# A change to a kernel

A Trainium2 kernel in Tile for eight cores. Each change is traced through the code before it is run; then its result is given, and at the end why.

## The inputs

From the reference program:

~~~python
kernel_name = 'mk_conv_preact_d2_conv_nchw512_8a238e'
~~~

The reference program's inputs, by name, type and shape, before any split over the cores:

~~~text
x: bfloat16 [8, 512, 32, 32]
L0_conv_cv1_w: bfloat16 [512, 512, 1, 1]
L0_conv_cv1_bn: bfloat16 [4, 512]
L0_conv_cv2_w: bfloat16 [512, 1024, 1, 1]
L0_conv_cv2_bn: bfloat16 [4, 512]
L0_conv_m_cv1_w: bfloat16 [2, 256, 256, 3, 3]
L0_conv_m_cv1_bn: bfloat16 [2, 4, 256]
L0_conv_m_qkv_w: bfloat16 [2, 768, 256, 1, 1]
L0_conv_m_rw: bfloat16 [2, 1, 4, 64, 1, 32]
L0_conv_m_rh: bfloat16 [2, 1, 4, 64, 32, 1]
L0_conv_m_cv2_w: bfloat16 [2, 256, 256, 1, 1]
L0_conv_m_cv2_bn: bfloat16 [2, 4, 256]
L1_conv_conv: bfloat16 [512, 512, 1, 1]
L1_conv_S: bfloat16 [512, 16]
L1_conv_T: bfloat16 [512, 16]
~~~

## The kernel

This version passes the check below. Parts that the changes do not touch are left out, as marked.

~~~python
import functools
from contextlib import ExitStack
from concourse import mybir
from concourse.libnrt import (
    PhysicalAddress,
    get_dma_mask_from_physical,
    logical_to_physical_core_id,
)
BF = mybir.dt.bfloat16
F32 = mybir.dt.float32
ALU = mybir.AluOpType
ACTF = mybir.ActivationFunctionType
AX = mybir.AxisListType
ET = mybir.EngineType
ALL = [list(range(8))]
LIMIT = 60.0
QK2 = (LIMIT * 8.0) ** 2
ICR = [(0, 12), (12, 12), (24, 8)]
def input_shard_spec():
    return {
        "x": (("core_a", "core_b", "hbm"), None, None, None),
        "L0_conv_m_cv1_w": ("hbm", "core_a", "core_b", None, None),
        "L0_conv_m_qkv_w": ("hbm", "core_a", "core_b", None, None),
        "L0_conv_m_cv2_w": ("hbm", "core_a", "core_b", None, None),
        "L0_conv_cv2_w": (None, ("core_a", "core_b", "hbm"), None, None),
        "L1_conv_conv": (None, ("core_a", "core_b"), None, None),
        "L1_conv_S": (("core_a", "core_b"), None),
    }
@functools.cache
def _to_rank0(node_id_4):
    phys = [logical_to_physical_core_id(lg, node_id_4, trn_type="TRN2") for lg in range(128)]
    plan = {}
    for lg, ps in enumerate(phys):
        r = lg % 8
        pd = phys[lg - r]
        plan[ps] = (r, pd, get_dma_mask_from_physical(ps, pd) if r else 0)
    return tuple(plan[p] for p in range(128))
def kernel(tc, ins, outs):
    with tc.sbuf_pool(name="flag", bufs=1) as flag:
        safe = flag.tile([1, 1], mybir.dt.int32, name="all_safe")
        with ExitStack() as es:
            _Kernel(tc, ins, outs[0], es, safe).run()
        ok = tc.nc.values_load(safe[:], min_val=0, max_val=1)
        with tc.If(ok == 0):
            with ExitStack() as es:
                _Kernel(tc, ins, outs[0], es, None).run()
class _Kernel:
# ... lines 48 to 62 left out
    def ct(self, shape, dt, name, tag=None):
        return self.cst.tile(shape, dt, name=name, tag=tag or name)
    def ov(self, shape, dt, name):
        t = self.ovp.tile(shape, dt, name=name, offset=self.ov_at)
        n = mybir.dt.size(dt)
        for d in shape[1:]:
            n *= d
        self.ov_at += (n + 31) // 32 * 32
        return t
    def wt(self, shape, dt, name, **k):
        return self.wrk.tile(shape, dt, name=name, tag=k.pop("tag", name), **k)
    def loads(self):
        ct, ins, sp, act = self.ct, self.ins, self.sp, self.act
        self.x = [ct([128, 1024], BF, f"x{c}") for c in range(4)]
        xin = ins["x"][0].rearrange("(c p) h w -> c p (h w)", p=128)
# ... lines 78 to 88 left out
        def ld(c):
            sp.dma_start(out=self.x[c][:], in_=xin[c])
# ... lines 91 to 109 left out
    def constants(self):
        ct, pool, dve = self.ct, self.pool, self.dve
        self.identf = ct([128, 128], F32, "identf")
        self.ident = ct([128, 128], BF, "ident")
        pool.memset(self.identf[:], 1.0)
        pool.affine_select(out=self.identf[:], in_=self.identf[:], pattern=[[-1, 128]], base=0,
                           channel_multiplier=1, compare_op=ALU.is_equal, fill=0.0)
        pool.tensor_copy(self.ident[:], self.identf[:])
        self.gavg = ct([128, 128], F32, "gavg")
        pool.memset(self.gavg[:], 1.0 / 16.0)
        gv = self.gavg[:].rearrange("p (g s) -> p g s", s=16)
        pool.affine_select(out=gv, in_=gv, pattern=[[-16, 8], [0, 16]], base=0, channel_multiplier=1,
                           compare_op=ALU.is_ge, fill=0.0)
        pool.affine_select(out=gv, in_=gv, pattern=[[16, 8], [0, 16]], base=15, channel_multiplier=-1,
                           compare_op=ALU.is_ge, fill=0.0)
        self.onesf = ct([128, 128], F32, "onesf")
        pool.memset(self.onesf[:], 1.0)
        self.mhalf = ct([128, 4], F32, "mhalf")
        pool.memset(self.mhalf[:], -0.5)
        self.onesb = ct([128, 128], BF, "onesb")
        pool.memset(self.onesb[:], 1.0)
        self.heads = ct([128, 2], BF, "heads")
        pool.memset(self.heads[:], 0.0)
        pool.memset(self.heads[0:64, 0:1], 1.0)
        pool.memset(self.heads[64:128, 1:2], 1.0)
        self.nrm = ct([128, 2, 2, 2, 2], F32, "nrm")
        self.myok = ct([128, 4], F32, "myok")
        pool.memset(self.myok[:], 1.0)
        self.warm = ct([128, 512], BF, "warm")
        pool.memset(self.warm[:], 0.0)
    def constants2(self):
        ct, pool = self.ct, self.pool
        self.yp = [[ct([128, 34, 34], BF, f"yp{n}{k}") for k in range(2)] for n in range(3)]
        for n in range(3):
            for k in range(2):
                self.border(self.yp[n][k])
        self.v = ct([128, 8, 4, 65], BF, "v")
        pool.memset(self.v[:, :, :, 64:65], 1.0)
        self.iota = self.ov([128, 512], F32, "l_iota")
        pool.iota(self.iota[:], pattern=[[1, 512]], base=0, channel_multiplier=0, allow_small_or_imprecise_dtypes=True)
        self.own = ct([128, 4], F32, "l_own")
        pool.iota(self.own[:], pattern=[[128, 4]], base=0, channel_multiplier=1, allow_small_or_imprecise_dtypes=True)
    def border(self, y):
        self.pool.memset(y[:, 0:34:33, :], 0.0)
        self.pool.memset(y[:, 1:33, 0:34:33], 0.0)
    def warm_up(self, n):
        ps = self.psA.tile([128, 512], F32, name="pwu", tag="a0")
        for _ in range(n):
            self.pe.matmul(ps[:], lhsT=self.warm[:, 0:128], rhs=self.warm[:], start=True, stop=True)
    def rel_pos(self):
        self.rsum = [self.ct([128, 2, 1024], BF, f"rsum{n}") for n in range(2)]
        for n in range(2):
            for p in range(2):
                self.pool.tensor_tensor(self.rsum[n][:, p].rearrange("q (a b) -> q a b", b=32),
                                        self.rht[:, n, p, :].unsqueeze(2).to_broadcast([128, 32, 32]),
                                        self.rwt[:, n, p, :].unsqueeze(1).to_broadcast([128, 32, 32]), op=ALU.add)
    def bn_prep(self):
        ct, pe, dve, act = self.ct, self.pe, self.dve, self.act
        bnT = self.psM.tile([128, 64], BF, name="bnT", tag="m")
        pe.transpose(bnT[:], self.bnr[:], self.ident[0:64, 0:64])
        bn = ct([128, 64], F32, "bn")
        dve.tensor_copy(bn[:], bnT[:])
        self.bns = ct([128, 16], F32, "bns")
        self.bnb = ct([128, 16], F32, "bnb")
        self.hs = ct([128, 16], F32, "hs")
        self.hb = ct([128, 16], F32, "hb")
        var = ct([128, 16], F32, "bnv")
        bns, bnb = self.bns, self.bnb
        a = bn[:, 0:32].rearrange("p (s a t) -> p s a t", s=2, a=4)
        b = bn[:, 32:64].rearrange("p (s a t) -> p s a t", s=4, a=4)
        def v4(t):
            return t[:, 0:8].rearrange("p (s t) -> p s t", s=2), t[:, 8:16].rearrange("p (s t) -> p s t", s=4)
        va, vb = v4(var)
        dve.tensor_scalar_add(va, a[:, :, 3], 0.001)
        dve.tensor_scalar_add(vb, b[:, :, 3], 0.001)
        act.activation(var[:], var[:], ACTF.Sqrt)
        if True:
            dve.reciprocal(var[:], var[:])
            for src, (vv, ss, bb) in ((a, [v4(t)[0] for t in (var, bns, bnb)]), (b, [v4(t)[1] for t in (var, bns, bnb)])):
                dve.tensor_mul(ss, src[:, :, 0], vv)
                dve.tensor_mul(bb, src[:, :, 2], ss)
                dve.tensor_sub(bb, src[:, :, 1], bb)
            dve.tensor_scalar_mul(self.hs[:], bns[:], 0.5)
            dve.tensor_scalar_mul(self.hb[:], bnb[:], 0.5)
    def gn_coef(self, mom, k, name):
        dve, wt = self.dve, self.wt
        gp = self.psM.tile([128, k, 2], F32, name=f"gp{name}", tag="m")
        self.pe.matmul(gp[:].rearrange("p a b -> p (a b)"), lhsT=self.gavg[:], rhs=mom[:].rearrange("p a b -> p (a b)"),
                       start=True, stop=True)
        g = wt([128, k, 2], F32, f"g{name}")
        dve.tensor_copy(g[:], gp[:])
        v = wt([128, k], F32, f"v{name}")
        dve.tensor_mul(v[:], g[:, :, 0], g[:, :, 0])
        dve.tensor_sub(v[:], g[:, :, 1], v[:])
        dve.tensor_scalar(v[:], v[:], 0.0, 1e-5, op0=ALU.max, op1=ALU.add)
        rstd = wt([128, k], F32, f"rs{name}")
        if name == "n2":
            self.pool.tensor_tensor(rstd[:], v[:], self.mhalf[:, 0:k], op=ALU.pow)
        else:
            self.act.activation(v[:], v[:], ACTF.Sqrt)
            dve.reciprocal(rstd[:], v[:])
        nb = wt([128, k], F32, f"nb{name}")
        dve.scalar_tensor_tensor(nb[:], g[:, :, 0], -1.0, rstd[:], op0=ALU.mult, op1=ALU.mult)
        return rstd, nb
    def gn1(self):
        dve, act, wt = self.dve, self.act, self.wt
        mv = wt([128, 4, 2], F32, "mv1")
        scr = wt([128, 1024], BF, "scr1", bufs=1)
        sq = wt([128, 2], F32, "sq1")
        act.activation(scr[:], self.x[3][:], ACTF.Square, accum_out=sq[:, 1:2])
        act.activation(scr[:], self.x[3][:], ACTF.Identity, accum_out=sq[:, 0:1])
        for c in range(3):
            st = wt([128, 2, 6], F32, f"st{c}")
            for h in range(2):
                dve.bn_stats(st[:, h], self.x[c][:, h * 512:(h + 1) * 512])
            dve.bn_aggr(mv[:, c], st[:].rearrange("p a b -> p (a b)"))
        m2 = wt([128, 3], F32, "m21")
        dve.tensor_mul(m2[:], mv[:, 0:3, 0], mv[:, 0:3, 0])
        dve.tensor_scalar_mul(mv[:, 3], sq[:], 1.0 / 1024.0)
        dve.tensor_add(mv[:, 0:3, 1], mv[:, 0:3, 1], m2[:])
        src = self.mw1n[:].rearrange("p (i k) -> p i k", k=9)
        self.warm_up(4)
        self.transposes([src[:, :, k] for k in range(9)], self.sh1[:].rearrange("p (k o) -> p k o", o=128), [act])
        self.share(0, self.g1, self.sh1)
        self.transposes([self.w1n[:, ot, it * 128:(it + 1) * 128] for it in range(4) for ot in range(4)],
                        self.w1T[:].rearrange("p a b o -> p (a b) o"), [dve])
        rs, nb = self.gn_coef(mv, 4, "n1")
        self.warm_up(6)
        self.xn = [self.ct([128, 1024], BF, f"xn{c}") for c in range(4)]
        for c in range(4):
            if c == 3:
                act.activation(self.xn[c][:], self.x[c][:], ACTF.Identity, scale=rs[:, c:c + 1], bias=nb[:, c:c + 1])
            else:
                dve.tensor_scalar(self.xn[c][:], self.x[c][:], rs[:, c:c + 1], nb[:, c:c + 1], op0=ALU.mult, op1=ALU.add)
    def transposes(self, blocks, dst, engs):
        for n, s in enumerate(range(0, len(blocks), 8)):
            b = blocks[s:s + 8]
            pt = self.psM.tile([128, 8, 128], BF, name="pt", tag="m")
            for k, ap in enumerate(b):
                self.pe.transpose(pt[:, k], ap, self.ident[:])
            e = engs[n % len(engs)]
            (self.act.copy if e is self.act else e.tensor_copy)(dst[:, s:s + len(b)], pt[:, 0:len(b)])
    def share(self, k, dst, src):
        cc = self.cc
        inc = cc.remote_dma_broadcast_einops(dst[:], src[:], remote_sem=cc.sems[k], repeat="R p f -> S p R f")
        cc.wait_inc(cc.sems[k], inc, acquire=[dst[:]])
    def l1_prep(self):
        ct, dve, act, pe, wt = self.ct, self.dve, self.act, self.pe, self.wt
        iota, own = self.iota, self.own
        stt = self.stt
# ... lines 260 to 262 left out
        dve.tensor_tensor(e[:], stt[:], mx[:].unsqueeze(2).to_broadcast([128, 5, 16]), op=ALU.subtract)
        act.activation(e[:], e[:], ACTF.Exp)
        yield
        sm = ct([128, 5], F32, "l_sm")
        em = ct([128, 5], F32, "l_em")
        dve.tensor_reduce(sm[:], e[:], axis=AX.X, op=ALU.add)
        dve.tensor_reduce(em[:], e[:], axis=AX.X, op=ALU.max)
        gain = ct([128, 5], F32, "l_gain")
# ... lines 271 to 274 left out
        dve.scalar_tensor_tensor(eq[:], eq[:], -1024.0, iota[:, 0:16].unsqueeze(1).to_broadcast([128, 5, 16]),
                                 op0=ALU.mult, op1=ALU.add)
        idx = ct([128, 5], F32, "l_idx")
        dve.tensor_reduce(idx[:], eq[:], axis=AX.X, op=ALU.min)
        dve.tensor_scalar_add(idx[:], idx[:], 1024.0)
        def row_bcast(cols, nt, dt, idm, on, name):
            dg = wt([128, 4, 128], dt, "dg")
            for t in range(nt):
                dve.tensor_scalar_mul(dg[:, t], idm[:], cols[:, t:t + 1])
            yield
            ps = self.psM.tile([128, nt * 128], F32, name="prow", tag="m")
            for t in range(nt):
                pe.matmul(ps[:, t * 128:(t + 1) * 128], lhsT=on[:], rhs=dg[:, t], start=True, stop=True)
            r = self.ov([128, nt * 128], F32, f"l_row{name}")
            dve.tensor_copy(r[:], ps[:])
            return r
        srow = yield from row_bcast(idx[:, 0:1], 1, F32, self.identf, self.onesf, "s")
        trow = yield from row_bcast(idx[:, 1:5], 4, F32, self.identf, self.onesf, "t")
        dve.scalar_tensor_tensor(trow[:], trow[:], 512.0, iota[:], op0=ALU.mult, op1=ALU.add)
        key = ct([128, 4], F32, "l_key")
        dve.scalar_tensor_tensor(key[:], idx[:, 1:5], 512.0, own[:], op0=ALU.mult, op1=ALU.add)
        rk = ct([128, 4], F32, "l_rk")
        for t in range(4):
            scr = wt([128, 512], F32, "l_scr", tag="th", bufs=3)
            dve.tensor_scalar(scr[:], trow[:], key[:, t:t + 1], 0.0, op0=ALU.is_lt, op1=ALU.add, accum_out=rk[:, t:t + 1])
            yield
        rrow = yield from row_bcast(rk, 4, F32, self.identf, self.onesf, "r")
        rr = ct([128, 4], F32, "l_rr")
        for t in range(4):
            scr = wt([128, 512], F32, "l_scr2", tag="hh", bufs=3)
            dve.scalar_tensor_tensor(scr[:], iota[:], rk[:, t:t + 1], rrow[:], op0=ALU.is_equal, op1=ALU.mult,
                                     accum_out=rr[:, t:t + 1])
            yield
        wm = self.ov([128, 4, 128], BF, "l_wm")
        pm = self.ov([128, 4, 512], BF, "l_pm")
        for t in range(4):
            dve.scalar_tensor_tensor(wm[:, t], srow[:], idx[:, 1 + t:2 + t], self.wLn[:, t], op0=ALU.is_equal, op1=ALU.mult)
            dve.tensor_scalar(pm[:, t], iota[:], rr[:, t:t + 1], gain[:, 1 + t:2 + t], op0=ALU.is_equal, op1=ALU.mult)
            yield
        ps = self.psM.tile([128, 512], F32, name="pwl", tag="m")
        for t in range(4):
            pe.matmul(ps[:], lhsT=wm[:, t], rhs=pm[:, t], start=(t == 0), stop=(t == 3))
        dve.tensor_scalar_mul(self.sh3[:, 512:1024], ps[:], gain[:, 0:1])
        self.share(2, self.g3, self.sh3)
    def mw1(self, n, it, k, mt):
        return self.g1[:, mt * 4 + it * 2 + n, k * 128:(k + 1) * 128]
    def qkv(self, n, it, ot):
        return self.g2[:, (ot // 3) * 4 + it * 2 + n, (ot % 3) * 128:(ot % 3 + 1) * 128]
    def mw2(self, n, it, mt):
        return self.g2[:, mt * 4 + it * 2 + n, 384:512]
    def w2(self, it, mt):
        return self.g3[:, it, mt * 128:(mt + 1) * 128]
    def wL(self, it, mt):
        return self.g3[:, 2 * it, 512 + mt * 128:512 + (mt + 1) * 128]
    def silu_steps(self, ps, w, si, done):
        th = self.wt([128, 512], F32, "th", bufs=3)
        hh = self.wt([128, 512], F32, "hh", bufs=3)
        self.dve.tensor_scalar(hh[:, 0:w], ps, self.hs[:, si:si + 1], self.hb[:, si:si + 1], op0=ALU.mult, op1=ALU.add)
        yield
        self.act.activation(th[:, 0:w], hh[:, 0:w], ACTF.Tanh)
        yield
        done(th[:, 0:w], hh[:, 0:w])
    def silu(self, dst, ps, si):
        self.act.activation(dst, ps, ACTF.Silu, bias=self.bnb[:, si:si + 1], scale=self.bns[:, si:si + 1])
    def cv1(self, ot, h):
        ps = self.psM.tile([128, 512], F32, name="pc1", tag="m")
        for it in range(4):
            self.pe.matmul(ps[:], lhsT=self.w1T[:, it, ot], rhs=self.xn[it][:, h * 512:(h + 1) * 512],
                           start=(it == 0), stop=(it == 3))
        if ot >= 2:
            self.silu(self.yp[0][ot - 2][:, 1 + 16 * h:17 + 16 * h, 1:33], ps[:].rearrange("p (a b) -> p a b", b=32), ot)
        else:
            self.silu(self.t1[ot][:, h * 512:(h + 1) * 512], ps[:], ot)
    def conv(self, n, mt, r0, nr, tanh):
        y = self.yp[n]
        box = {}
        def mm(it, k):
            if "ps" not in box:
                box["ps"] = self.psM.tile([128, 512], F32, name="pcv", tag="m")
# ... lines 354 to 357 left out
            if it == 1 and k == 8:
                dst = self.z[n][mt][:, r0 * 32:(r0 + nr) * 32]
                if not tanh:
                    return self.silu(dst, ps, 8 + 2 * n + mt)
                return self.silu_steps(ps, nr * 32, 8 + 2 * n + mt, lambda th, hh: self.dve.scalar_tensor_tensor(
                    dst, th, 1.0, hh, op0=ALU.add, op1=ALU.mult))
        return [(nr * 32 / 1950, functools.partial(mm, it, k)) for it in range(2) for k in range(9)]
    def qk(self, n, p, h, which=(0, 1)):
        sl = slice(h * 512, (h + 1) * 512)
        for wh in which:
            ps = self.psM.tile([128, 512], F32, name="pqk", tag="m")
            for it in range(2):
                self.pe.matmul(ps[:], lhsT=self.qkv(n, it, 2 * wh + p), rhs=self.z[n][it][:, sl],
                               start=(it == 0), stop=(it == 1))
            if wh == 0:
                self.dve.tensor_copy(self.q[:, p, sl], ps[:])
            else:
                self.dve.tensor_add(self.k[:, p, sl], ps[:], self.rsum[n][:, p, sl])
    def vv(self, n, jp):
        ps = self.psM.tile([128, 2, 4, 64], F32, name="pv", tag="m")
        for jj in range(2):
            jt = 2 * jp + jj
            for half in range(2):
                for it in range(2):
                    self.pe.matmul(ps[:, jj, 2 * half:2 * half + 2].rearrange("p a b -> p (a b)"),
                                   lhsT=self.z[n][it][:, jt * 128:(jt + 1) * 128], rhs=self.qkv(n, it, 4 + half),
                                   start=(it == 0), stop=(it == 1))
        self.dve.tensor_copy(self.v[:, 2 * jp:2 * jp + 2, :, 0:64], ps[:])
    def cv2_rhs(self, it, c):
        r0, nr = ICR[c]
        if it < 2:
            return self.t1[it][:, r0 * 32:(r0 + nr) * 32]
        return self.yp[(it - 2) // 2][it % 2][:, 1 + r0:1 + r0 + nr, 1:33]
    def cv2_mm(self, ps, mt, it, c):
        self.pe.matmul(ps, lhsT=self.w2(it, mt), rhs=self.cv2_rhs(it, c), start=(it == 0), stop=(it == 7))
    def cv2(self, mt, c):
        box = {}
        w = ICR[c][1] * 32
        def mm(it):
            if it == 0:
                box["ps"] = self.psM.tile([128, 512], F32, name="pc2", tag="m")
            self.cv2_mm(box["ps"][:, 0:w], mt, it, c)
            if it == 7:
                return self.cv2_steps(box["ps"][:, 0:w], mt, c)
        return [(w / 1950, functools.partial(mm, it)) for it in range(8)]
    def cv2_part(self, mt, c):
        box = {}
        w = ICR[c][1] * 32
        sl = slice(ICR[c][0] * 32, ICR[c][0] * 32 + w)
        def mm(it):
            if it == 0:
                box["ps"] = self.psM.tile([128, 512], F32, name="pc2", tag="m")
            self.pe.matmul(box["ps"][:, 0:w], lhsT=self.w2(it, mt), rhs=self.cv2_rhs(it, c), start=(it == 0), stop=(it == 5))
            if it == 5:
                self.part[mt] = self.wt([128, 384], BF, f"part{mt}", bufs=1)
                self.dve.tensor_copy(self.part[mt][:, 0:w], box["ps"][:, 0:w])
        return [(w / 1950, functools.partial(mm, it)) for it in range(6)]
    def cv2_steps(self, ps, mt, c):
        def done(th, hh):
            sv = self.wt([128, 512], F32, "sv", bufs=4)
            self.dve.scalar_tensor_tensor(sv[:, 0:ps.shape[-1]], th, 1.0, hh, op0=ALU.add, op1=ALU.mult)
            self.x1_sum(mt, c, sv)
        yield from self.silu_steps(ps, ps.shape[-1], 4 + mt, done)
        yield
        self.x1_sq(mt, c)
    def x1_sum(self, mt, c, sv):
        r0, nr = ICR[c]
        sl = slice(r0 * 32, (r0 + nr) * 32)
        self.dve.scalar_tensor_tensor(self.x1[mt][:, sl], sv[:, 0:nr * 32], 1.0, self.x[mt][:, sl], op0=ALU.mult,
                                      op1=ALU.add, accum_out=self.sums[:, mt, 0, c:c + 1])
    def x1_sq(self, mt, c, dve=False):
        r0, nr = ICR[c]
        x1 = self.x1[mt][:, r0 * 32:(r0 + nr) * 32]
        scr = self.wt([128, 512], BF, "sqs")
        acc = self.sums[:, mt, 1, c:c + 1]
        if dve:
            self.dve.scalar_tensor_tensor(scr[:, 0:nr * 32], x1, 1.0, x1, op0=ALU.mult, op1=ALU.mult, accum_out=acc)
        else:
            self.act.activation(scr[:, 0:nr * 32], x1, ACTF.Square, accum_out=acc)
    def norms_sq(self, n):
        if n == 0:
            ts = [self.ct([128, 2, 1024], BF, f"sq{i}", tag=f"x1{2 + i}") for i in range(2)]
            self.sq = [[t[:, p] for p in range(2)] for t in ts]
        else:
            t = self.ct([128, 2, 1024], BF, "sq2", tag="x13")
            self.sq = [[self.ct([128, 1024], BF, f"sq3{p}", tag=f"z0{p}")[:] for p in range(2)], [t[:, p] for p in range(2)]]
        for i, t in enumerate((self.q, self.k)):
            for p in range(2):
                self.pool.tensor_tensor(self.sq[i][p], t[:, p], t[:, p], op=ALU.mult)
    def norms(self, n):
        ps = self.psM.tile([128, 2, 2, 2, 8], F32, name="pn", tag="m")
        for i in range(2):
            for p in range(2):
                for b in range(8):
                    self.pe.matmul(ps[:, i, p, :, b], lhsT=self.sq[i][p][:, b * 128:(b + 1) * 128], rhs=self.heads[:],
                                   start=True, stop=True)
        self.dve.tensor_reduce(self.nrm[:, n], ps[:], axis=AX.X, op=ALU.max)
    def x1_alloc(self, ms):
        for m in ms:
            self.x1[m] = self.ct([128, 1024], F32, f"x1{m}")
    def check_bound(self):
        pe, dve, ct = self.pe, self.dve, self.ct
        ps = self.psM.tile([16, 128], F32, name="pnt", tag="m")
        pe.transpose(ps[:], self.nrm[:].rearrange("p n i a b -> p (n i a b)"), self.identf[:])
        m1 = ct([16, 1], F32, "nm1")
        dve.tensor_reduce(m1[:], ps[:], axis=AX.X, op=ALU.max)
        yield
        ps = self.psM.tile([1, 16], F32, name="pnu", tag="m")
        pe.transpose(ps[:], m1[:], self.identf[0:16, 0:16])
# ... lines 467 to 473 left out
        self.share(3, self.oks, self.myok)
        yield
    def all_ok(self):
        t = self.ct([1, 1], F32, "nall")
        self.dve.tensor_reduce(t[:], self.oks[0:1, :, 0], axis=AX.X, op=ALU.min)
        self.dve.tensor_copy(self.all_safe[:], t[:])
    def rows_with_max(self, c, p):
        pe, act, dve, wt = self.pe, self.act, self.dve, self.wt
        r0, nr = ICR[c]
        if p == 0:
            self.ao[c] = wt([128, 3, 256], BF, "ao")
        for ib in range(nr // 4):
            i0 = r0 * 32 + ib * 128
            for e in range(2):
                hd = slice(e * 64, (e + 1) * 64)
                ps = self.psS.tile([128, 2, 512], F32, name="pss", tag="s")
                for h in range(2):
                    pe.matmul(ps[:, h], lhsT=self.q[hd, p, i0:i0 + 128], rhs=self.k[hd, p, h * 512:(h + 1) * 512],
                              start=True, stop=True)
                mx = wt([128, 1], F32, "mx")
                dve.tensor_reduce(mx[:], ps[:].rearrange("p a b -> p (a b)"), axis=AX.X, op=ALU.max)
                dve.tensor_scalar_mul(mx[:], mx[:], -0.125)
                a = wt([128, 8, 128], BF, "am")
                act.activation(a[:].rearrange("p a b -> p (a b)"), ps[:].rearrange("p a b -> p (a b)"), ACTF.Exp,
                               scale=0.125, bias=mx[:])
                pt = self.psM.tile([128, 8, 128], BF, name="pt", tag="m")
                for jt in range(8):
# ... lines 501 to 503 left out
                po = self.psA.tile([128, 65], F32, name="pav", tag="a0")
# ... lines 505 to 509 left out
    def attention_with_max(self, n, side, fills):
        self.ao = {}
        self.drain(fills[0][2])
        for p in range(2):
            for h in range(2):
# ... lines 515 to 517 left out
        for _ in side:
            pass
        self.drain(fills[1][2])
        for c in range(3):
            for p in range(2):
                self.rows_with_max(c, p)
            if c < 2:
                self.tasks.append(self.epi(n, c))
                self.drain([])
                if 2 + c < len(fills):
                    self.drain(fills[2 + c][2])
    def advance(self):
        for t in list(self.tasks):
            if next(t, self) is self:
                self.tasks.remove(t)
    def spend(self, fill, us):
        while fill and us > 0:
            c, f = fill.pop(0)
            g = f()
            us -= c
            if g is not None and next(g, self) is not self:
                self.tasks.append(g)
        return us
    def drain(self, fill, gap=1.0):
        while fill or self.tasks:
            self.advance()
            self.spend(fill, gap)
    def attention(self, n, pre, fills):
        pe, act, dve = self.pe, self.act, self.dve
        q, k, v = self.q, self.k, self.v
        steps = [(c, p, jt) for c in range(3) for p in range(2) for jt in range(8)]
# ... lines 549 to 551 left out
        def S(s):
            c, p, jt = steps[s]
            r0, nr = ICR[c]
            w = nr * 32
            ps = self.psS.tile([128, 2, 512], F32, name="pss", tag="s")
            for e in range(2):
                pe.matmul(ps[:, e, 0:w], lhsT=k[e * 64:(e + 1) * 64, p, jt * 128:(jt + 1) * 128],
                          rhs=q[e * 64:(e + 1) * 64, p, r0 * 32:r0 * 32 + w], start=True, stop=True)
            a = self.wt([128, 2, 384], BF, "a", bufs=4)
            act.activation(a[:, :, 0:w], ps[:, :, 0:w], ACTF.Exp, scale=0.125)
            a_of[s] = a
        def AV(s):
            c, p, jt = steps[s]
            nb = ICR[c][1] // 4
            if jt == 0:
                acc[0] = [self.psA.tile([128, 512], F32, name="pav", tag=f"a{l}") for l in range(2)]
            a = a_of.pop(s)
            for ib in range(nb):
                for e in range(2):
                    c0 = (ib * 2 + e) * 65
                    for l in range(2):
                        pe.matmul(acc[0][l][:, c0:c0 + 65], lhsT=a[l * 64:(l + 1) * 64, e, ib * 128:(ib + 1) * 128],
                                  rhs=v[l * 64:(l + 1) * 64, jt, 2 * p + e, :], start=(jt == 0 and c0 == 0), stop=(jt == 7),
                                  skip_group_check=True)
            if jt == 7:
                w = nb * 130
                if p == 0:
                    self.ao[c] = self.wt([128, 3, 256], BF, "ao")
# ... lines 580 to 583 left out
                rc = self.wt([128, 6, 1], F32, "rc")
                dve.reciprocal(rc[:, 0:2 * nb], s3[:, :, 64:65])
                dve.tensor_mul(self.ao[c][:, 0:nb, p * 128:(p + 1) * 128].rearrange("p a (e d) -> p a e d", d=64),
                               s3[:, :, 0:64].rearrange("p (a e) d -> p a e d", e=2),
                               rc[:, 0:2 * nb].rearrange("p (a e) o -> p a e o", e=2).to_broadcast([128, nb, 2, 64]))
        N = len(steps)
        def ahead(s):
            for f in pre.get(s, []):
                g = f()
                if g is not None:
                    self.tasks.append(g)
# ... lines 595 to 597 left out
        for s in range(N):
# ... lines 599 to 604 left out
            if not hold:
                for t in todo:
                    AV(t)
                todo = []
            self.advance()
            for i, (a, b, fill) in enumerate(fills):
                if a <= s <= b and fill:
                    credit[i] = credit.get(i, 0.0) + sum(c for c, _ in fill) / (b - s + 1) if s < b else 1e9
                    if credit[i] > 0.7 or hold or s == b:
                        credit[i] = self.spend(fill, max(credit[i], 0.3))
        AV(N - 1)
    def epi(self, n, c):
        r0, nr = ICR[c]
        w, nb = nr * 32, nr // 4
        aoT = self.wt([128, 2, 384], BF, "aoT")
        for p in range(2):
            pt = self.psM.tile([128, 384], BF, name="pat", tag="m")
            for ib in range(nb):
                self.pe.transpose(pt[:, ib * 128:(ib + 1) * 128], self.ao[c][:, ib, p * 128:(p + 1) * 128], self.ident[:])
            self.dve.tensor_copy(aoT[:, p, 0:w], pt[:, 0:w])
            yield
        pend = []
        def finish(mt):
            def done(th, hh):
                zs = self.wt([128, 384], BF, "zs")
                self.dve.scalar_tensor_tensor(zs[:, 0:w], th, 1.0, hh, op0=ALU.add, op1=ALU.mult)
                self.dve.tensor_add(self.yp[n + 1][mt][:, 1 + r0:1 + r0 + nr, 1:33], self.yp[n][mt][:, 1 + r0:1 + r0 + nr, 1:33],
                                    zs[:, 0:w].rearrange("p (a b) -> p a b", b=32))
            return done
        for mt in range(2):
            ps = self.psM.tile([128, 512], F32, name="pm2", tag="m")
            for p in range(2):
                self.pe.matmul(ps[:, 0:w], lhsT=self.mw2(n, p, mt), rhs=aoT[:, p, 0:w], start=(p == 0), stop=(p == 1))
            for g in list(pend):
                if next(g, self) is self:
                    pend.remove(g)
            pend.append(self.silu_steps(ps[:, 0:w], w, 12 + 2 * n + mt, finish(mt)))
            next(pend[-1])
            yield
        while pend:
            for g in list(pend):
                if next(g, self) is self:
                    pend.remove(g)
            yield
    def run(self):
        tc = self.tc
        ct = self.ct
        self.g1 = self.ov([128, 8, 1152], BF, "g1")
        self.g2 = ct([128, 8, 512], BF, "g2")
        self.g3 = ct([128, 8, 1024], BF, "g3")
        self.sh1 = self.ov([128, 1152], BF, "sh1")
        self.sh2 = self.ov([128, 512], BF, "sh2")
        self.sh3 = self.ov([128, 1024], BF, "sh3")
        self.loads()
        self.oks = ct([128, 8, 4], F32, "oks")
        with tc.collective(replica_groups=ALL, stream=self.stream, shared_outs=[self.g1[:], self.g2[:], self.g3[:], self.oks[:]], sems=4) as cc:
            self.cc = cc
            with tc.manual_schedule(engines={ET.PE, ET.Activation, ET.DVE}):
                self.compute()
            if not self.with_max:
                self.all_ok()
        self.gather()
    def compute(self):
        ct, pe, act, dve = self.ct, self.pe, self.act, self.dve
        P = functools.partial
        self.tasks, self.part = [], {}
        self.w1T = self.ov([128, 4, 4, 128], BF, "w1T")
        self.t1 = [ct([128, 1024], BF, f"t1{k}") for k in range(2)]
        self.z = [[ct([128, 1024], BF, f"z{n}{k}") for k in range(2)] for n in range(2)]
        self.q = self.ov([128, 2, 1024], BF, "q")
        self.k = self.ov([128, 2, 1024], BF, "k")
        self.x1 = {}
        self.x1_alloc((0, 1))
        self.sums = ct([128, 4, 2, 3], F32, "sums")
        self.constants()
        self.gn1()
        self.bn_prep()
        self.constants2()
        for h in range(2):
            for ot in (2, 3):
                self.cv1(ot, h)
        self.transposes([self.qkvn[:, t] for t in range(3)] + [self.mw2n[:]],
                        self.sh2[:].rearrange("p (k o) -> p k o", o=128), [dve])
        self.share(1, self.g2, self.sh2)
        self.rel_pos()
        self.transposes([self.w2n[:, t] for t in range(4)], self.sh3[:, 0:512].rearrange("p (k o) -> p k o", o=128), [dve])
        side = self.l1_prep()
        first = [f for mt in range(2) for _, f in self.conv(0, mt, 0, 16, tanh=False)]
        for i, f in enumerate(first):
            f()
            if i % 3 == 2:
                next(side, None)
        second = self.conv(0, 0, 16, 16, True) + self.conv(0, 1, 16, 16, True)
        def rest(side):
            more = 1
            while more:
                more = next(side, 0) != 0
                yield
                yield
        def pre_of(n, fill):
            sp = lambda us: P(lambda: self.spend(fill, us) and None)
            return {0: [sp(1.0), P(self.qk, n, 0, 0), sp(1.0), P(self.vv, n, 0), sp(0.5)],
                    4: [self.advance, P(self.qk, n, 1, 0, (0,)), self.advance, P(self.qk, n, 1, 0, (1,)), self.advance,
                        P(self.vv, n, 1), P(self.qk, n, 0, 1, (1,))],
                    5: [P(self.vv, n, 2)], 7: [P(self.vv, n, 3)], 9: [P(self.qk, n, 1, 1, (1,))],
                    11: [P(self.qk, n, 0, 1, (0,))], 13: [P(self.qk, n, 1, 1, (0,))],
                    20: [P(self.epi, n, 0)], 35: [P(self.epi, n, 1)]}
        def conv(n, r0, nr):
            return self.conv(n, 0, r0, nr, True) + self.conv(n, 1, r0, nr, True)
        pre = pre_of(0, second)
        pre[6] = [P(rest, side)]
# ... lines 716 to 718 left out
        if self.with_max:
            self.attention_with_max(0, side, fills[:3])
        else:
            self.attention(0, pre, fills)
            c21 = c21[10:]
# ... lines 724 to 726 left out
        self.finish_attention(0, c21)
        self.drain(c21)
        self.x1_alloc((2, 3) if self.with_max else (2,))
        second = conv(1, 23, 9)
        pre = pre_of(1, second)
# ... lines 732 to 736 left out
        if self.with_max:
            self.attention_with_max(1, [], fills)
        else:
            self.attention(1, pre, fills)
        self.end_phase()
        mom = ct([128, 4, 2], F32, "mom2")
        dve.tensor_reduce(mom[:], self.sums[:], axis=AX.X, op=ALU.add)
        dve.tensor_scalar_mul(mom[:], mom[:], 1.0 / 1024.0)
        self.warm_up(8)
        rs, nb = self.gn_coef(mom, 4, "n2")
        x1n = [ct([128, 1024], BF, f"x1n{c}", tag=f"xn{c}") for c in range(4)]
        x1 = self.x1
        for h in range(2):
            sl = slice(h * 512, (h + 1) * 512)
            for c in range(4):
                if c == 2:
                    act.activation(x1n[c][:, sl], x1[c][:, sl], ACTF.Identity, scale=rs[:, c:c + 1], bias=nb[:, c:c + 1])
                elif c == 3:
                    self.pool.tensor_scalar(x1n[c][:, sl], x1[c][:, sl], rs[:, c:c + 1], nb[:, c:c + 1], op0=ALU.mult, op1=ALU.add)
                else:
                    dve.tensor_scalar(x1n[c][:, sl], x1[c][:, sl], rs[:, c:c + 1], nb[:, c:c + 1], op0=ALU.mult, op1=ALU.add)
        self.fin = [ct([128, 1024], BF, f"fin{m}", tag=f"z{m // 2}{m % 2}") for m in range(4)]
        pl = []
        for mt in range(4):
            if mt < 2:
                t = self.psS.tile([128, 2, 512], F32, name="pl", tag="s")
                pl.append([t[:, 0], t[:, 1]])
            elif mt == 2:
                pl.append([self.psA.tile([128, 512], F32, name="pl", tag=f"a{l}")[:] for l in range(2)])
            else:
                pl.append([self.psM.tile([128, 512], F32, name="pl", tag="m")[:] for _ in range(2)])
        for mt in range(4):
            for h in range(2):
                sl = slice(h * 512, (h + 1) * 512)
                for it in range(4):
                    pe.matmul(pl[mt][h], lhsT=self.wL(it, mt), rhs=x1n[it][:, sl], start=(it == 0), stop=(it == 3))
                dve.tensor_add(self.fin[mt][:, sl], pl[mt][h], x1[mt][:, sl])
    def end_phase(self):
        pe, act, dve = self.pe, self.act, self.dve
        n, c = 1, 2
        r0, nr = ICR[c]
        w = nr * 32
        w1 = ICR[1][1] * 32
        dum = self.wt([128, 1], F32, "dum")
        act.activation(dum[:], self.bnb[:, 0:1], ACTF.Silu)
        late, pss = [], []
        for mt in range(4):
            if mt % 2 == 0:
                t = self.psS.tile([128, 2, 512], F32, name="pc4", tag="s")
            pss.append(t[:, mt % 2, 0:w])
            late += [functools.partial(self.cv2_mm, pss[mt], mt, it, 2) for it in range(6)]
        svs = {}
        def run(k):
            for f in late[:k]:
                f()
            del late[:k]
        def fin_mm(mt):
            ps = self.psM.tile([128, 512], F32, name="pc3", tag="m")
            pe.matmul(ps[:, 0:w1], lhsT=self.ident[:], rhs=self.part[mt][:, 0:w1], start=True, stop=False)
            for it in (6, 7):
                pe.matmul(ps[:, 0:w1], lhsT=self.w2(it, mt), rhs=self.cv2_rhs(it, 1), start=False, stop=(it == 7))
            svs[mt] = self.wt([128, 512], F32, "sv", bufs=4)
            self.silu(svs[mt][:, 0:w1], ps[:, 0:w1], 4 + mt)
        aoT = self.wt([128, 2, 384], BF, "aoT")
        def tr(p):
            pt = self.psA.tile([128, 384], BF, name="pat", tag="a0")
            for ib in range(nr // 4):
                pe.transpose(pt[:, ib * 128:(ib + 1) * 128], self.ao[c][:, ib, p * 128:(p + 1) * 128], self.ident[:])
            dve.tensor_copy(aoT[:, p, 0:w], pt[:, 0:w])
        run(6)
        fin_mm(0)
        run(4)
        tr(0)
        fin_mm(1)
        run(2)
        tr(1)
        run(6)
        zs = []
        for mt in range(2):
            ps = self.psA.tile([128, 512], F32, name="pm2", tag=f"a{1 - mt}")
            for p in range(2):
                pe.matmul(ps[:, 0:w], lhsT=self.mw2(n, p, mt), rhs=aoT[:, p, 0:w], start=(p == 0), stop=(p == 1))
            zs.append(self.wt([128, 384], BF, "zs"))
            self.silu(zs[mt][:, 0:w], ps[:, 0:w], 12 + 2 * n + mt)
            dve.tensor_add(self.yp[n + 1][mt][:, 1 + r0:1 + r0 + nr, 1:33], self.yp[n][mt][:, 1 + r0:1 + r0 + nr, 1:33],
                           zs[mt][:, 0:w].rearrange("p (a b) -> p a b", b=32))
        run(6)
        fin_mm(2)
        fin_mm(3)
        for mt in range(4):
            self.x1_sum(mt, 1, svs[mt])
            self.x1_sq(mt, 1)
        for mt in range(4):
            for it in (6, 7):
                self.cv2_mm(pss[mt], mt, it, 2)
            sv = self.wt([128, 512], F32, "sv", bufs=4)
            self.silu(sv[:, 0:w], pss[mt], 4 + mt)
            self.x1_sum(mt, 2, sv)
            self.x1_sq(mt, 2, dve=(mt >= 2))
    def finish_attention(self, n, fill):
        self.spend(fill, 1.5)
        self.tasks.append(self.epi(n, 2))
        self.drain(fill, 0.6)
    def cv1_fill(self):
        out = []
        for ot in range(2):
            for h in range(2):
                box = {}
                def mm(it, ot=ot, h=h, box=box):
                    sl = slice(h * 512, (h + 1) * 512)
                    if it == 0:
                        box["ps"] = self.psM.tile([128, 512], F32, name="pc1", tag="m")
                    self.pe.matmul(box["ps"][:], lhsT=self.w1T[:, it, ot], rhs=self.xn[it][:, sl], start=(it == 0), stop=(it == 3))
                    if it == 3:
                        return self.silu_steps(box["ps"][:], 512, ot, lambda th, hh: self.dve.scalar_tensor_tensor(
                            self.t1[ot][:, sl], th, 1.0, hh, op0=ALU.add, op1=ALU.mult))
                out += [(0.263, functools.partial(mm, it)) for it in range(4)]
        return out
    def gather(self):
        tc, sp, act, fin = self.tc, self.sp, self.act, self.fin
        recv = self.ovp.tile([128, 4, 7, 1024], BF, name="recv", offset=0)
        ov = self.out.rearrange("b (m p) h w -> m p b (h w)", p=128)
        same = _to_rank0(0) == _to_rank0(1)
        with tc.collective(replica_groups=ALL, stream=self.stream, shared_outs=[recv[:]], sems=4) as cc:
            for arm in tc.SwitchCoreId([ET.Pool, ET.SP, ET.Activation], n=128 if same else 512):
                par = arm.node_id_4 & 1
                rank, pd, mask = _to_rank0(par)[arm.pa.phys]
                pa = PhysicalAddress.from_phys(pd)
                if rank == 0:
                    cc.wait_entry_barrier(synchronizes=[recv[:]])
                    for m in range(4):
                        sp.dma_start(out=ov[m, :, 0], in_=fin[m][:])
                    n_inc = sum(_to_rank0(par)[logical_to_physical_core_id(arm.logical % 128 + s, par, trn_type="TRN2")][2].bit_count()
                                for s in range(1, 8))
                    for m in range(4):
                        cc.wait_inc(cc.sems[m], n_inc, acquire=[recv[:, m]])
                        (sp if m % 2 else act).dma_start(out=ov[m, :, 1:8], in_=recv[:, m])
                else:
                    for m in range(4):
                        cc.remote_dma(recv[:, m, rank - 1], fin[m][:], remote_sem=cc.sems[m], pid=pa.pnc,
                                      routing_id=pa.rid, dma_engine_mask=mask)
~~~

## The check

Each version is built for the chip and then run in the instruction-level simulator with its race detector on. The run must end, and the outputs must be finite and agree with the reference within bounds. A version can fail by a data race, a semaphore race, a deadlock, NaN or inf, wrong values, a read of memory that it has not written, or a refusal by the build. The simulator fills memory that was never written with NaN and refuses most reads of bytes that still belong to an earlier tile. Tile gives a tile its slot at its first write; tiles of one tag take their slots in the order in which the code first writes them, while other ready work may be reordered; a deadlock over slots is found when the kernel is built.

## Change 1, to the kernel above

~~~diff
--- before.py
+++ after.py
@@ -182,7 +182,9 @@
         va, vb = v4(var)
         dve.tensor_scalar_add(va, a[:, :, 3], 0.001)
         dve.tensor_scalar_add(vb, b[:, :, 3], 0.001)
+        yield
         act.activation(var[:], var[:], ACTF.Sqrt)
+        yield
         if True:
             dve.reciprocal(var[:], var[:])
             for src, (vv, ss, bb) in ((a, [v4(t)[0] for t in (var, bns, bnb)]), (b, [v4(t)[1] for t in (var, bns, bnb)])):
@@ -216,6 +218,8 @@
         mv = wt([128, 4, 2], F32, "mv1")
         scr = wt([128, 1024], BF, "scr1", bufs=1)
         sq = wt([128, 2], F32, "sq1")
+        dum = wt([128, 1], F32, "dum")
+        act.activation(dum[:], self.onesf[:, 0:1], ACTF.Sqrt)
         act.activation(scr[:], self.x[3][:], ACTF.Square, accum_out=sq[:, 1:2])
         act.activation(scr[:], self.x[3][:], ACTF.Identity, accum_out=sq[:, 0:1])
         for c in range(3):
@@ -229,18 +233,24 @@
         dve.tensor_add(mv[:, 0:3, 1], mv[:, 0:3, 1], m2[:])
         src = self.mw1n[:].rearrange("p (i k) -> p i k", k=9)
         self.warm_up(4)
+        bnp = self.bn_prep()
+        next(bnp)
         self.transposes([src[:, :, k] for k in range(9)], self.sh1[:].rearrange("p (k o) -> p k o", o=128), [act])
         self.share(0, self.g1, self.sh1)
+        next(bnp)
+        rs, nb = self.gn_coef(mv, 4, "n1")
+        act.activation(dum[:], self.onesf[:, 0:1], ACTF.Silu)
         self.transposes([self.w1n[:, ot, it * 128:(it + 1) * 128] for it in range(4) for ot in range(4)],
-                        self.w1T[:].rearrange("p a b o -> p (a b) o"), [dve])
-        rs, nb = self.gn_coef(mv, 4, "n1")
-        self.warm_up(6)
+                        self.w1T[:].rearrange("p a b o -> p (a b) o"), [act])
+        self.warm_up(4)
         self.xn = [self.ct([128, 1024], BF, f"xn{c}") for c in range(4)]
-        for c in range(4):
-            if c == 3:
-                act.activation(self.xn[c][:], self.x[c][:], ACTF.Identity, scale=rs[:, c:c + 1], bias=nb[:, c:c + 1])
-            else:
-                dve.tensor_scalar(self.xn[c][:], self.x[c][:], rs[:, c:c + 1], nb[:, c:c + 1], op0=ALU.mult, op1=ALU.add)
+        for h in range(2):
+            sl = slice(h * 512, (h + 1) * 512)
+            for c in range(4):
+                dve.tensor_scalar(self.xn[c][:, sl], self.x[c][:, sl], rs[:, c:c + 1], nb[:, c:c + 1], op0=ALU.mult, op1=ALU.add)
+            if h == 0:
+                for _ in bnp:
+                    pass
     def transposes(self, blocks, dst, engs):
         for n, s in enumerate(range(0, len(blocks), 8)):
             b = blocks[s:s + 8]
@@ -295,13 +305,13 @@
         dve.scalar_tensor_tensor(key[:], idx[:, 1:5], 512.0, own[:], op0=ALU.mult, op1=ALU.add)
         rk = ct([128, 4], F32, "l_rk")
         for t in range(4):
-            scr = wt([128, 512], F32, "l_scr", tag="th", bufs=3)
+            scr = wt([128, 512], F32, "l_scr", tag="th", bufs=4)
             dve.tensor_scalar(scr[:], trow[:], key[:, t:t + 1], 0.0, op0=ALU.is_lt, op1=ALU.add, accum_out=rk[:, t:t + 1])
             yield
         rrow = yield from row_bcast(rk, 4, F32, self.identf, self.onesf, "r")
         rr = ct([128, 4], F32, "l_rr")
         for t in range(4):
-            scr = wt([128, 512], F32, "l_scr2", tag="hh", bufs=3)
+            scr = wt([128, 512], F32, "l_scr2", tag="hh", bufs=4)
             dve.scalar_tensor_tensor(scr[:], iota[:], rk[:, t:t + 1], rrow[:], op0=ALU.is_equal, op1=ALU.mult,
                                      accum_out=rr[:, t:t + 1])
             yield
@@ -326,13 +336,17 @@
         return self.g3[:, it, mt * 128:(mt + 1) * 128]
     def wL(self, it, mt):
         return self.g3[:, 2 * it, 512 + mt * 128:512 + (mt + 1) * 128]
-    def silu_steps(self, ps, w, si, done):
-        th = self.wt([128, 512], F32, "th", bufs=3)
-        hh = self.wt([128, 512], F32, "hh", bufs=3)
+    def silu_steps(self, ps, w, si, done, lag=False):
+        th = self.wt([128, 512], F32, "th", bufs=4)
+        hh = self.wt([128, 512], F32, "hh", bufs=4)
         self.dve.tensor_scalar(hh[:, 0:w], ps, self.hs[:, si:si + 1], self.hb[:, si:si + 1], op0=ALU.mult, op1=ALU.add)
         yield
+        if lag:
+            yield
         self.act.activation(th[:, 0:w], hh[:, 0:w], ACTF.Tanh)
         yield
+        if lag:
+            yield
         done(th[:, 0:w], hh[:, 0:w])
     def silu(self, dst, ps, si):
         self.act.activation(dst, ps, ACTF.Silu, bias=self.bnb[:, si:si + 1], scale=self.bns[:, si:si + 1])
@@ -414,10 +428,10 @@
         return [(w / 1950, functools.partial(mm, it)) for it in range(6)]
     def cv2_steps(self, ps, mt, c):
         def done(th, hh):
-            sv = self.wt([128, 512], F32, "sv", bufs=4)
+            sv = self.wt([128, 384], F32, "sv", bufs=4)
             self.dve.scalar_tensor_tensor(sv[:, 0:ps.shape[-1]], th, 1.0, hh, op0=ALU.add, op1=ALU.mult)
             self.x1_sum(mt, c, sv)
-        yield from self.silu_steps(ps, ps.shape[-1], 4 + mt, done)
+        yield from self.silu_steps(ps, ps.shape[-1], 4 + mt, done, lag=True)
         yield
         self.x1_sq(mt, c)
     def x1_sum(self, mt, c, sv):
@@ -428,7 +442,7 @@
     def x1_sq(self, mt, c, dve=False):
         r0, nr = ICR[c]
         x1 = self.x1[mt][:, r0 * 32:(r0 + nr) * 32]
-        scr = self.wt([128, 512], BF, "sqs")
+        scr = self.wt([128, 384], BF, "sqs")
         acc = self.sums[:, mt, 1, c:c + 1]
         if dve:
             self.dve.scalar_tensor_tensor(scr[:, 0:nr * 32], x1, 1.0, x1, op0=ALU.mult, op1=ALU.mult, accum_out=acc)
@@ -678,7 +692,6 @@
         self.sums = ct([128, 4, 2, 3], F32, "sums")
         self.constants()
         self.gn1()
-        self.bn_prep()
         self.constants2()
         for h in range(2):
             for ot in (2, 3):
@@ -795,7 +808,7 @@
             pe.matmul(ps[:, 0:w1], lhsT=self.ident[:], rhs=self.part[mt][:, 0:w1], start=True, stop=False)
             for it in (6, 7):
                 pe.matmul(ps[:, 0:w1], lhsT=self.w2(it, mt), rhs=self.cv2_rhs(it, 1), start=False, stop=(it == 7))
-            svs[mt] = self.wt([128, 512], F32, "sv", bufs=4)
+            svs[mt] = self.wt([128, 384], F32, "sv", bufs=4)
             self.silu(svs[mt][:, 0:w1], ps[:, 0:w1], 4 + mt)
         aoT = self.wt([128, 2, 384], BF, "aoT")
         def tr(p):
@@ -804,8 +817,11 @@
                 pe.transpose(pt[:, ib * 128:(ib + 1) * 128], self.ao[c][:, ib, p * 128:(p + 1) * 128], self.ident[:])
             dve.tensor_copy(aoT[:, p, 0:w], pt[:, 0:w])
         run(6)
+        self.advance()
         fin_mm(0)
+        self.advance()
         run(4)
+        self.drain([])
         tr(0)
         fin_mm(1)
         run(2)
@@ -829,7 +845,7 @@
         for mt in range(4):
             for it in (6, 7):
                 self.cv2_mm(pss[mt], mt, it, 2)
-            sv = self.wt([128, 512], F32, "sv", bufs=4)
+            sv = self.wt([128, 384], F32, "sv", bufs=4)
             self.silu(sv[:, 0:w], pss[mt], 4 + mt)
             self.x1_sum(mt, 2, sv)
             self.x1_sq(mt, 2, dve=(mt >= 2))
@@ -849,7 +865,7 @@
                     self.pe.matmul(box["ps"][:], lhsT=self.w1T[:, it, ot], rhs=self.xn[it][:, sl], start=(it == 0), stop=(it == 3))
                     if it == 3:
                         return self.silu_steps(box["ps"][:], 512, ot, lambda th, hh: self.dve.scalar_tensor_tensor(
-                            self.t1[ot][:, sl], th, 1.0, hh, op0=ALU.add, op1=ALU.mult))
+                            self.t1[ot][:, sl], th, 1.0, hh, op0=ALU.add, op1=ALU.mult), lag=True)
                 out += [(0.263, functools.partial(mm, it)) for it in range(4)]
         return out
     def gather(self):
~~~

### Trace

1. The diff, hunk by hunk.
 - `bn_prep` gains two `yield`s around `act.activation(var[:], var[:], ACTF.Sqrt)` and becomes a generator. Tiles: `bnT` (psM tag `m`), `bn`, `bnv`, `bns`, `bnb`, `hs`, `hb`.
 - `gn1`, top: new `dum` [128,1] F32 in the work pool, with a Sqrt of `self.onesf[:, 0:1]` on ScalarE.
 - `gn1`, rest: `bnp` is created and stepped twice. `gn_coef` moves before the `w1T` transposes, whose evacuation moves to ScalarE. A Silu is written into `dum`, warm-up goes 6 to 4, `xn` is written in halves on VectorE only, and `bnp` is exhausted after h=0.
 - `l_scr`, `l_scr2` and `silu_steps`: tags `th` and `hh` go from 3 to 4 slots. `silu_steps` gains `lag`, two extra yields.
 - `cv2_steps`: `sv` 512 to 384, `lag=True`. `x1_sq`: `sqs` 512 to 384.
 - `compute`: the call `self.bn_prep()` goes.
 - `end_phase`: `sv` 384 at two places; two `self.advance()` and one `self.drain([])`.
 - `cv1_fill`: `lag=True`.

2. Does the generator run to its end? The first `next(bnp)` runs through `dve.tensor_scalar_add(vb, ...)` and stops. The second issues the Sqrt and stops. `for _ in bnp: pass` runs the reciprocal, both `(ss, bb)` passes, `hs` and `hb`; `if True:` holds no further yield. No call raises StopIteration. The locals `var`, `a`, `b`, `va`, `vb` survive in the frame.

3. Who reads `bns`, `bnb`, `hs`, `hb` first? For `bns` and `bnb` it is `cv1(2, 0)` in `compute`, through `silu`, after `gn1` and `constants2`; `hs` and `hb` are read later, in `silu_steps`. They are written at h=0 inside `gn1`, so write precedes read in traced order. The Sqrt on ScalarE sits between VectorE's adds and VectorE's reciprocal on the same `var` tile, so tracked dependencies order all three.

4. New operands in `gn1`. `onesf` is filled by `pool.memset(self.onesf[:], 1.0)` in `constants()`, which `compute` calls before `gn1`, so the dummy Sqrt and Silu read written SBUF. Both write the same `dum`, on one engine, and nobody reads it. The later `dum` in `end_phase` has the same shape and tag. `ident`, used by `bnT`, is also from `constants()`; `bnr` is not written in printed code, and the loads are partly left out, but `self.loads()` runs before `compute`, as it did for the old call.

5. Can the moved PE, ScalarE and VectorE order in `gn1` form a cycle over tag `m`? The slot count is left out, so take two as a strict case. `bnT` takes slot 0, released by `dve.tensor_copy(bn[:], bnT[:])`. Nine `sh1` blocks give two `pt` tiles: the first takes slot 1, the second takes slot 0 after `bnT`. Both are released by ScalarE copies. `gp` follows, released by `dve.tensor_copy(g[:], gp[:])`. Then the 16 `w1T` blocks give two `pt` tiles, released by ScalarE.
 ScalarE order: Square, Identity, copy of 8, copy of 1, Sqrt of `var`, Sqrt of `v`, Silu, copy, copy. Sqrt of `v` needs VectorE's `v`, which needs `gp`, whose matmul stands on PE before the `w1T` transposes. Every wait points to an instruction traced earlier, so no cycle forms.

6. Legality of the moved evacuation: `self.act.copy(dst, pt)` reads bf16 from PSUM and writes SBUF. The Trainium skill's PSUM page allows ScalarE PSUM reads of any dtype at element alignment. `pt` is 8*128*2 = 2048 bytes, one bank.

7. `xn` halves: h=0 writes columns 0:512 of four tiles, h=1 writes 512:1024. `rs[:, c:c+1]` and `nb[:, c:c+1]` are both F32 pointer scalars. `cv1(ot, h)` reads `xn[it][:, h*512:(h+1)*512]`, entirely written before `gn1` returns.

8. Shrunken tiles. `sv` is indexed `0:nr*32`; `ICR` gives 384, 384, 256, so 384 columns suffice. `svs` uses w1 = 384 and the last loop w = 256. `sqs` uses `0:nr*32` as well. `cv1_fill` uses 512 columns, but only in `th` and `hh`, which stay 512 wide. The printed code has no other `sv` user.

9. Space: `th` and `hh` add 2*2048 = 4096 bytes per partition; `sv` gives back 4*512 = 2048; `sqs` gives back 256 per slot. Net growth is at most 2048 less the `sqs` part. The total cannot be formed, because the pool sizes are partly left out. Every printed user of `th` and `hh` says 4, so slot counts agree.

10. Can the lag leave five `hh` tiles alive on VectorE's fixed order? A lagged task writes `hh` at its start. Advance 1 only yields, advance 2 issues Tanh, advance 3 yields, advance 4 runs `done`. In `drain` with gap 1.0, `cv1_fill` costs 0.263 each, so four pops (1.052) start one silu per loop. Loop i starts task i; loop i+4 first advances, finishing task i, then starts task i+4. Live `hh` are i+1 to i+4: four, exactly the slots. `cv2` with w=384 costs 0.197*8 = 1.575 per silu, so fewer overlap. `th` lives only from advance 2 to advance 4.

11. Does `epi` add to that? It starts `silu_steps` without lag: mt0 writes `hh`; one step later mt0 does Tanh and mt1 writes `hh`; then mt0 finishes. Two are live for a short stretch. With lagged tasks of one every two advances or slower (two live), the sum is four. With one per advance it would be six and VectorE would wait on itself. The fill windows in `compute` are partly left out, so the rate at steps 20 and 35 cannot be read. Sixteen `cv1_fill` entries total 4.2, and spread over ten steps give one silu per 2.5 steps. This stays a possible deadlock without a printed line that forces it.

12. `finish_attention(0, c21)` also overlaps `epi` with a fill at gap 0.6. `cv2` reads `w2` with `it` 6, 7 from `yp[2]`, which only block 1 produces, so `c21` cannot validly hold full `cv2` entries there. Its defining lines are left out. At 0.6 per loop even `cv1_fill` starts a silu about every second loop.

13. Leftovers at the end of attention 1. A `cv2_steps` task begun in the last steps may now be unfinished. `end_phase` advances twice, then `self.drain([])` loops `while fill or self.tasks` until empty. So `x1_sum` and `x1_sq` of those tasks are traced before `dve.tensor_reduce(mom[:], self.sums[:], ...)`.

14. `sv` slots there: `fin_mm(0)` writes `svs[0]` first and holds it until `x1_sum(mt, 1, svs[mt])` after `fin_mm(3)`. Any drained task that still has `done` ahead of it would then write an `sv` and consume it at once in `x1_sum`. `svs[1]`, `svs[2]`, `svs[3]` follow. If slots went strictly round, `svs[3]` could then land on the slot of `svs[0]`; slots come from a free pool, and a drained one would be free by then. Four held at once equals the four slots.

15. Do delayed writes meet early reads? `t1` is written by lagged `done` and read by `cv2_rhs(it < 2)`, in block 1 work; `finish_attention(0, c21)` drains all tasks first. PSUM tiles are read in the first step of `silu_steps`, before any lag, so `m` slots are held no longer. The fallback pass with `safe` None enters `end_phase` with whatever `attention_with_max` leaves; its drains also run until tasks are empty.

16. Weighing: the riskiest new access is the longer-held `hh`, bounded by four live in the printed drains and the four slots; its overlap with `epi` at hidden fill rates is the main doubt, then unseen SBUF headroom. The reordered normalisation prologue closes on traced order. No printed line forces a failure, so a pass is the forecast, with a slot deadlock as the chief alternative.

Verdict before the run: it passes the check (chance of passing: 75 in 100).

### Result

The version passed the check.

## Why change 1 passed

A near version read memory that it had not written, or went out of bounds:

~~~text
concourse.bass_interp.WorkerFailure: Worker process crashed during simulation: 1 (exit code 1), 3 (exit code 1), 4 (exit code 1), 5 (exit code 1), 6 (exit code 1), 7 (exit code 1), 8 (exit code 1)
Worker 1 raised RuntimeError: Attempt to read data for sbuf tensor sums_173 (id: 39) accessed memory that's partially uninitialized
(The other workers' errors are in this exception's `raised`, and on stderr.)
~~~

From that version to this one:

~~~diff
--- before.py
+++ after.py
@@ -818,6 +818,9 @@
             dve.tensor_copy(aoT[:, p, 0:w], pt[:, 0:w])
         run(6)
+        self.advance()
         fin_mm(0)
+        self.advance()
         run(4)
+        self.drain([])
         tr(0)
         fin_mm(1)
~~~

The weak place is the hand-over from `attention(1, ...)` to `end_phase`. With `lag=True`, a `cv2_steps` task needs five resumptions after its start instead of three: the lag yield, Tanh, the lag yield, `done` with `x1_sum`, then `x1_sq`. The last two write columns of `self.sums` through `accum_out`. A task started in the final attention steps can therefore still be in `self.tasks` when `attention` returns, and no printed line of `compute` after `end_phase` resumes tasks.

The near version has the same lag but lacks the two `self.advance()` calls and `self.drain([])`. Its message says `sums_173` is "partially uninitialized": some of what was read had not been written. The reader is likely `dve.tensor_reduce(mom[:], self.sums[:], axis=AX.X, op=ALU.add)`, the printed whole-tile read. `end_phase` itself writes columns 1 and 2 of `sums` for every `mt`, so the missing ones lie in column 0; for which `mt` is not printed, and the fills of the second attention are left out.

The rule comes from the code: a generator's instructions exist only once it is resumed past them, and Tile cannot order what was never emitted. `drain` loops `while fill or self.tasks`, so `self.drain([])` alone would empty the list before `mom` is formed. The first `advance()` already resumes each leftover task once, before `fin_mm(0)`.

On a chip. No chip run of this version is shown, and a pass in the simulator leaves that open.

The trace in hindsight. Step 13 decided it: it names the unfinished `cv2_steps` tasks and the drain before the reduction, which is what the near version's message confirms. Step 12 is false in "even `cv1_fill` starts a silu about every second loop": at 0.6 a loop `spend` pops three 0.263 entries (0.6, 0.337, 0.074, then below zero), so, at four entries to a silu, four loops start three silus. Step 5's ScalarE order leaves out the dummy Sqrt into `dum` that stands before Square; it waits only on `onesf`, so the conclusion holds. Step 14 has `fin_mm(0)` write `svs[0]` first, but the first `self.advance()` stands before `fin_mm(0)`: a leftover task with `done` next would write its `sv` earlier; that `sv` would be consumed at once, so the slot count holds. Step 16 placed the main risk in `hh` slots rather than in the tail of tasks. The pass settles the doubts of steps 9 and 11 for this build: the space sufficed and no slot deadlock was found. Steps 9, 11 and 12 rested on left-out pool sizes and fill windows.

To carry over. When a change adds yields to generator tasks that write accumulator columns, count the resumptions each now needs and find the line that empties the task list before the columns are read together.
